# Match ids for three one-hot tables spread over the partitions by matmul, with an eight-slot match-id buffer and a shorter TensorE warm-up

A Trainium2 kernel in raw Bass, reviewed for correctness before it was run.

## The reference

~~~python
import numpy as np
import jax
import jax.numpy as jnp
def _softmax(x, axis=-1):
    return jax.nn.softmax(x, axis=axis)
def _gelu(x):
    return jax.nn.gelu(x, approximate=True)
def _silu(x):
    return jax.nn.silu(x)
def _sigmoid(x):
    return jax.nn.sigmoid(x)
def _layernorm(x, axis=-1, eps=1e-05):
    m = jnp.mean(x, axis=axis, keepdims=True)
    v = jnp.var(x, axis=axis, keepdims=True)
    return (x - m) / jnp.sqrt(v + eps)
def _scatter_add(tgt, idx, src, axis=0):
    return tgt.at[idx].add(src)
def _segment_sum(src, seg, n):
    return jax.ops.segment_sum(src, seg, n)
kernel_name = 'mk_dlrm_tower_d1_rec_r8_e23ac3'
def setup_inputs(seed: int=0):
    np.random.seed(seed)
    _w = jnp.asarray
    def _rec_inputs():
        import jax
        import jax.numpy as jnp
        _tk = jax.random.key(seed)
        ids = jnp.stack([jax.random.randint(jax.random.fold_in(_tk, 200 + f), (512,), 0, v, jnp.int32) for f, v in enumerate([12500, 1250, 12500, 1250, 12500, 12500, 125000, 12500, 12500, 1000, 1250, 1000, 12500, 1000, 12500, 12500, 1000, 1000, 1250, 1000, 1000, 1000, 1000, 1000, 1000, 1000])], axis=1)
        tbl_0 = 0.05 * jax.random.normal(jax.random.fold_in(_tk, 500 + 0), (12500, 128), jnp.float32)
        tbl_1 = 0.05 * jax.random.normal(jax.random.fold_in(_tk, 500 + 1), (1250, 128), jnp.float32)
        tbl_2 = 0.05 * jax.random.normal(jax.random.fold_in(_tk, 500 + 2), (12500, 128), jnp.float32)
        tbl_3 = 0.05 * jax.random.normal(jax.random.fold_in(_tk, 500 + 3), (1250, 128), jnp.float32)
        tbl_4 = 0.05 * jax.random.normal(jax.random.fold_in(_tk, 500 + 4), (12500, 128), jnp.float32)
        tbl_5 = 0.05 * jax.random.normal(jax.random.fold_in(_tk, 500 + 5), (12500, 128), jnp.float32)
        tbl_6 = 0.05 * jax.random.normal(jax.random.fold_in(_tk, 500 + 6), (125000, 128), jnp.float32)
        tbl_7 = 0.05 * jax.random.normal(jax.random.fold_in(_tk, 500 + 7), (12500, 128), jnp.float32)
        tbl_8 = 0.05 * jax.random.normal(jax.random.fold_in(_tk, 500 + 8), (12500, 128), jnp.float32)
        tbl_9 = 0.05 * jax.random.normal(jax.random.fold_in(_tk, 500 + 9), (1000, 128), jnp.float32)
        tbl_10 = 0.05 * jax.random.normal(jax.random.fold_in(_tk, 500 + 10), (1250, 128), jnp.float32)
        tbl_11 = 0.05 * jax.random.normal(jax.random.fold_in(_tk, 500 + 11), (1000, 128), jnp.float32)
        tbl_12 = 0.05 * jax.random.normal(jax.random.fold_in(_tk, 500 + 12), (12500, 128), jnp.float32)
        tbl_13 = 0.05 * jax.random.normal(jax.random.fold_in(_tk, 500 + 13), (1000, 128), jnp.float32)
        tbl_14 = 0.05 * jax.random.normal(jax.random.fold_in(_tk, 500 + 14), (12500, 128), jnp.float32)
        tbl_15 = 0.05 * jax.random.normal(jax.random.fold_in(_tk, 500 + 15), (12500, 128), jnp.float32)
        tbl_16 = 0.05 * jax.random.normal(jax.random.fold_in(_tk, 500 + 16), (1000, 128), jnp.float32)
        tbl_17 = 0.05 * jax.random.normal(jax.random.fold_in(_tk, 500 + 17), (1000, 128), jnp.float32)
        tbl_18 = 0.05 * jax.random.normal(jax.random.fold_in(_tk, 500 + 18), (1250, 128), jnp.float32)
        tbl_19 = 0.05 * jax.random.normal(jax.random.fold_in(_tk, 500 + 19), (1000, 128), jnp.float32)
        tbl_20 = 0.05 * jax.random.normal(jax.random.fold_in(_tk, 500 + 20), (1000, 128), jnp.float32)
        tbl_21 = 0.05 * jax.random.normal(jax.random.fold_in(_tk, 500 + 21), (1000, 128), jnp.float32)
        tbl_22 = 0.05 * jax.random.normal(jax.random.fold_in(_tk, 500 + 22), (1000, 128), jnp.float32)
        tbl_23 = 0.05 * jax.random.normal(jax.random.fold_in(_tk, 500 + 23), (1000, 128), jnp.float32)
        tbl_24 = 0.05 * jax.random.normal(jax.random.fold_in(_tk, 500 + 24), (1000, 128), jnp.float32)
        tbl_25 = 0.05 * jax.random.normal(jax.random.fold_in(_tk, 500 + 25), (1000, 128), jnp.float32)
        _rk = jax.random.fold_in(_tk, 7)
        r_dense_features = -0.000520686 + 1.00062 * jax.random.normal(jax.random.fold_in(_rk, 101), (512, 128), jnp.float32)
        W_top1 = 0.0405887 * jax.random.normal(jax.random.fold_in(_tk, 801), (607, 512), jnp.float32)
        W_top2 = 0.0441942 * jax.random.normal(jax.random.fold_in(_tk, 802), (512, 256), jnp.float32)
        W_top3 = 0.0625 * jax.random.normal(jax.random.fold_in(_tk, 803), (256, 1), jnp.float32)
        b_top1 = jnp.zeros((512,), jnp.float32)
        b_top2 = jnp.zeros((256,), jnp.float32)
        return (r_dense_features, ids, tbl_0, tbl_1, tbl_2, tbl_3, tbl_4, tbl_5, tbl_6, tbl_7, tbl_8, tbl_9, tbl_10, tbl_11, tbl_12, tbl_13, tbl_14, tbl_15, tbl_16, tbl_17, tbl_18, tbl_19, tbl_20, tbl_21, tbl_22, tbl_23, tbl_24, tbl_25, W_top1, b_top1, W_top2, b_top2, W_top3)
    r_dense_features, ids, tbl_0, tbl_1, tbl_2, tbl_3, tbl_4, tbl_5, tbl_6, tbl_7, tbl_8, tbl_9, tbl_10, tbl_11, tbl_12, tbl_13, tbl_14, tbl_15, tbl_16, tbl_17, tbl_18, tbl_19, tbl_20, tbl_21, tbl_22, tbl_23, tbl_24, tbl_25, W_top1, b_top1, W_top2, b_top2, W_top3 = _rec_inputs()
    def _L0_rec_setup():
        import jax, jax.numpy as jnp
        import numpy as np
        F = 26
        key = jax.random.key(seed)
        k1, k2 = jax.random.split(key)
        B, D = (2048, 128)
        dense_features = jax.random.normal(k1, (B, D), dtype=jnp.float32)
        sparse_features = jax.random.normal(k2, (B, F, D), dtype=jnp.float32)
        return {'dense_features': dense_features, 'sparse_features': sparse_features}
    _L0_rec_all = _L0_rec_setup()
    _L0_rec_in = {k: v for k, v in _L0_rec_all.items() if k in ()}
    del _L0_rec_all
    return {'r_dense_features': r_dense_features, 'ids': ids, 'tbl_0': tbl_0, 'tbl_1': tbl_1, 'tbl_2': tbl_2, 'tbl_3': tbl_3, 'tbl_4': tbl_4, 'tbl_5': tbl_5, 'tbl_6': tbl_6, 'tbl_7': tbl_7, 'tbl_8': tbl_8, 'tbl_9': tbl_9, 'tbl_10': tbl_10, 'tbl_11': tbl_11, 'tbl_12': tbl_12, 'tbl_13': tbl_13, 'tbl_14': tbl_14, 'tbl_15': tbl_15, 'tbl_16': tbl_16, 'tbl_17': tbl_17, 'tbl_18': tbl_18, 'tbl_19': tbl_19, 'tbl_20': tbl_20, 'tbl_21': tbl_21, 'tbl_22': tbl_22, 'tbl_23': tbl_23, 'tbl_24': tbl_24, 'tbl_25': tbl_25, 'W_top1': W_top1, 'b_top1': b_top1, 'W_top2': W_top2, 'b_top2': b_top2, 'W_top3': W_top3}
def reference(r_dense_features, ids, tbl_0, tbl_1, tbl_2, tbl_3, tbl_4, tbl_5, tbl_6, tbl_7, tbl_8, tbl_9, tbl_10, tbl_11, tbl_12, tbl_13, tbl_14, tbl_15, tbl_16, tbl_17, tbl_18, tbl_19, tbl_20, tbl_21, tbl_22, tbl_23, tbl_24, tbl_25, W_top1, b_top1, W_top2, b_top2, W_top3):
    import jax
    import jax.numpy as jnp
    def _L0_rec_ref(dense_features, sparse_features):
        import jax, jax.numpy as jnp
        import numpy as np
        F = 26
        B, D = dense_features.shape
        combined = jnp.concatenate((dense_features[:, None, :], sparse_features), axis=1)
        interactions = jnp.einsum('bfd,bgd->bfg', combined, combined)
        iu, ju = jnp.triu_indices(F + 1, k=1)
        interactions_flat = interactions[:, iu, ju]
        return jnp.concatenate((dense_features, interactions_flat), axis=1)
    e = jnp.stack([tbl_0[ids[:, 0]], tbl_1[ids[:, 1]], tbl_2[ids[:, 2]], tbl_3[ids[:, 3]], tbl_4[ids[:, 4]], tbl_5[ids[:, 5]], tbl_6[ids[:, 6]], tbl_7[ids[:, 7]], tbl_8[ids[:, 8]], tbl_9[ids[:, 9]], tbl_10[ids[:, 10]], tbl_11[ids[:, 11]], tbl_12[ids[:, 12]], tbl_13[ids[:, 13]], tbl_14[ids[:, 14]], tbl_15[ids[:, 15]], tbl_16[ids[:, 16]], tbl_17[ids[:, 17]], tbl_18[ids[:, 18]], tbl_19[ids[:, 19]], tbl_20[ids[:, 20]], tbl_21[ids[:, 21]], tbl_22[ids[:, 22]], tbl_23[ids[:, 23]], tbl_24[ids[:, 24]], tbl_25[ids[:, 25]]], axis=1)
    z = _L0_rec_ref(r_dense_features, e)
    z = z.reshape(z.shape[0], -1)
    h = jnp.concatenate([z, r_dense_features], axis=1)
    h = jnp.maximum(h @ W_top1 + b_top1, 0.0)
    h = jnp.maximum(h @ W_top2 + b_top2, 0.0)
    y = h @ W_top3
    return y
_drawn_inputs = setup_inputs
def setup_inputs(seed=0):
    import zlib
    import numpy as np
    out = dict(_drawn_inputs(seed))
    spreads = {'b_top1': (0.0, 0.1), 'b_top2': (0.0, 0.1)}
    factors = {}
    for name, (base, spread) in spreads.items():
        noise = np.random.default_rng([zlib.crc32(name.encode()), seed]).standard_normal(out[name].shape)
        drawn = base * np.exp(spread * noise) if base else spread * noise
        out[name] = jnp.asarray(drawn.astype(out[name].dtype))
    for name, factor in factors.items():
        out[name] = (out[name] * factor).astype(out[name].dtype)
    return out
~~~

## The kernel before

This version passed the check below.

~~~python
from contextlib import ExitStack
import numpy as np
import concourse.bass as bass
from concourse import mybir
F32 = mybir.dt.float32
F32R = mybir.dt.float32r
I32 = mybir.dt.int32
I16 = mybir.dt.int16
ALU = mybir.AluOpType
ACT = mybir.ActivationFunctionType
P = 128
BATCH = 512
TABLES = 26
SLOTS = TABLES + 1
D = 128
TILES = BATCH // P
N1, N2 = 512, 256
N1_BLOCKS, N2_BLOCKS = N1 // P, N2 // P
ONEHOT_TABLES = [9, 11, 13, 16, 17, 19, 20, 21, 22, 23, 24, 25]
ONEHOT_ROWS = 1000
CHUNKS_1H = 8
PARTS_1H = ONEHOT_ROWS // CHUNKS_1H
PART_PIECES = [slice(0, PARTS_1H // 16 * 16), slice(PARTS_1H // 16 * 16, PARTS_1H)]
NH = len(ONEHOT_TABLES)
FULL = 8
FIRST_TILE = [0] * FULL + [1] * (NH - FULL)
RAW = 4
IDS_GROUPS = [range(0, 1), range(1, 2), range(2, 4), range(4, 8), range(8, NH)]
IDS_GROUP = [g for g, group in enumerate(IDS_GROUPS) for i in group]
LO_EVERY = CHUNKS_1H // 2
IN_HALVES = 2
GATHER_TABLES = [t for t in range(TABLES) if t not in ONEHOT_TABLES] + ONEHOT_TABLES[FULL:]
NG = len(GATHER_TABLES)
SLOT_FEATURES = [0] + [t + 1 for t in GATHER_TABLES] + [t + 1 for t in ONEHOT_TABLES[:FULL]]
ONEHOT_SLOT = [SLOT_FEATURES.index(t + 1) for t in ONEHOT_TABLES]
GATHERED = [NG] + [NG - (NH - FULL)] * (TILES - 1)
FIRST_ROW = [sum(GATHERED[:t]) for t in range(TILES)]
def slot_groups(t):
    sizes = [4, 4, 4, 4, 2] if t == 0 else [4, 4, 4, 2] if t < TILES - 1 else [4, 4, 4, 1, 1]
    assert sum(sizes) == GATHERED[t]
    starts = [1 + sum(sizes[:g]) for g in range(len(sizes))]
    return [range(a, a + n) for a, n in zip(starts, sizes)]
GROUPS = [slot_groups(t) for t in range(TILES)]
QUAD = 32
QUADS = P // QUAD
COLUMNS = 2
PAIR = 2
GRAM_FILLS = 4
FILL = QUAD // GRAM_FILLS
ROW = SLOTS * QUAD
COLUMN_ROWS = P // COLUMNS // PAIR
EMB_ORDER = np.arange(BATCH).reshape(TILES, PAIR, COLUMNS, QUAD).transpose(0, 2, 3, 1).reshape(BATCH)
LANES = SLOTS - 1
HALF_LANES = LANES // 2
CHUNKS = 3
STEPS = (SLOTS + 1) // 2
RUNS = STEPS // CHUNKS
PAIR_READS = [(0, LANES, RUNS, 0, CHUNKS, 0, 1),
              (LANES * RUNS, HALF_LANES, 1, 0, 2, 0, STEPS - 1),
              (LANES * RUNS, HALF_LANES, 1, 2, 1, HALF_LANES, STEPS - 1)]
PAIR_PARTS = LANES * RUNS + HALF_LANES
PAIR_LOADS = QUADS + len(PAIR_READS) - 1
def pair_rows():
    place = {}
    for part, lanes, runs, chunk, chunks, i, k in PAIR_READS:
        for lane, run, c in np.ndindex(lanes, runs, chunks):
            place[(chunk + c, part + lane * runs + run)] = \
                divmod((SLOTS + 1) * (i + lane) + k + run * chunks + c, SLOTS)
    rows = [place[(c, p)] for c in range(CHUNKS) for p in range(PAIR_PARTS)]
    assert len({frozenset(r) for r in rows}) == len(rows) == SLOTS * (SLOTS - 1) // 2
    return rows
PAIR_ROWS = pair_rows()
ORDER = [("onehot", 0), ("onehot", 1), ("onehot", 2), ("transpose", 0, 0), ("onehot", 3), ("transpose", 0, 1),
         ("onehot", 4), ("transpose", 0, 2), ("onehot", 5), ("transpose", 0, 3), ("onehot", 6), ("transpose", 0, 4),
         ("onehot", 7), ("transpose", 1, 0), ("transpose", 1, 1), ("gram", 0), ("onehot", 8),
         ("onehot", 9), ("transpose", 1, 2), ("onehot", 10), ("transpose", 1, 3), ("transpose", 2, 0),
         ("onehot", 11), ("transpose", 2, 1), ("gram", 1), ("dense", 0), ("layer1", 0, 0), ("layer1", 0, 1),
         ("transpose", 2, 2), ("transpose", 2, 3), ("layer2", 0), ("dense", 1),
         ("gram", 2), ("layer3", 0), ("transpose", 3, 0),
         ("layer1", 1, 0), ("layer1", 1, 1), ("transpose", 3, 1), ("layer2", 1), ("transpose", 3, 2), ("dense", 2),
         ("transpose", 3, 3), ("transpose", 3, 4), ("layer3", 1),
         ("gram", 3), ("layer1", 2, 0), ("layer1", 2, 1), ("layer2", 2), ("dense", 3), ("layer3", 2),
         ("layer1", 3, 0), ("layer1", 3, 1), ("layer2", 3), ("layer3", 3)]
DENSE_PLACED_AFTER = ("onehot", 4)
UNITS = [s for s in ORDER if s[0] in ("onehot", "transpose")]
UNIT_OF = {s: u for u, s in enumerate(UNITS)}
WARM_UP = 8
def units_before_gram(t):
    needed = [s for s in UNITS if (FIRST_TILE[s[1]] if s[0] == "onehot" else s[1]) <= t]
    assert all(ORDER.index(s) < ORDER.index(("gram", t)) for s in needed)
    return max(UNIT_OF[s] for s in needed) + 1
def bank_turn(step):
    return [s for s in UNITS if s[0] == step[0]].index(step)
def units_before_reuse(step):
    kind = [s for s in UNITS if s[0] == step[0]]
    turn = kind.index(step)
    return UNIT_OF[kind[turn - 2]] + 1 if turn >= 2 else 0
def dlrm_tower(nc, dense, ids, onehot_ids, tables, w_pairs, w_dense, b1, w2, b2, w3, out):
    scratch = nc.dram_tensor("pair_scratch", [TILES * QUADS * COLUMN_ROWS * ROW], F32, kind="Internal").ap()
    with ExitStack() as ctx:
        def sb(name, shape, dt=F32):
            return ctx.enter_context(nc.sbuf_tensor(name, shape, dt))
        def sem(name):
            return ctx.enter_context(nc.semaphore(name))
        emb = sb("emb", [P, BATCH // PAIR, SLOTS, PAIR])
        dense_sb = sb("dense_sb", [P, BATCH])
        rows = sb("rows", [P, sum(GATHERED), D])
        gather_ids = sb("gather_ids", [P, TILES, NG], I32)
        match_ids = sb("match_ids", [P, NH, BATCH], I16)
        table_raw = sb("table_raw", [PARTS_1H, RAW, CHUNKS_1H * D])
        table_hi = sb("table_hi", [PARTS_1H, 2, CHUNKS_1H * D], F32R)
        table_lo = sb("table_lo", [PARTS_1H, 2, CHUNKS_1H * D], F32R)
        onehot = sb("onehot", [PARTS_1H, 2, CHUNKS_1H, BATCH], F32R)
        row_numbers_int = sb("row_numbers_int", [PARTS_1H, CHUNKS_1H], I32)
        row_numbers = sb("row_numbers", [PARTS_1H, CHUNKS_1H])
        act_warm_up = sb("act_warm_up", [PARTS_1H, 1])
        identity = sb("identity", [P, P])
        gram_rows = sb("gram_rows", [P, 2, PAIR, ROW])
        pairs = sb("pairs", [PAIR_PARTS, TILES, QUADS * CHUNKS * QUAD])
        w1_pairs = sb("w1_pairs", [PAIR_PARTS, CHUNKS, N1])
        w1_dense_parts = sb("w1_dense_parts", [P, 2, N1])
        w1_dense = sb("w1_dense", [P, N1])
        w2_sb = sb("w2_sb", [P, N1_BLOCKS, N2])
        w3_sb = sb("w3_sb", [P, N2_BLOCKS])
        b1_sb = sb("b1_sb", [P, N1_BLOCKS])
        b2_sb = sb("b2_sb", [P, N2_BLOCKS])
        hidden1 = sb("hidden1", [P, 2, N1_BLOCKS, P])
        hidden2 = sb("hidden2", [P, 2, N2_BLOCKS, P])
        y_sb = sb("y_sb", [1, BATCH])
        def psum(name):
            return ctx.enter_context(nc.psum_tensor(name, [P, 512], F32))
        onehot_bank = [psum(f"onehot_bank{i}") for i in range(2)]
        transpose_bank = [psum(f"transpose_bank{i}") for i in range(2)]
        gram_bank = [psum(f"gram_bank{i}") for i in range(2)]
        layer1_bank = [psum(f"layer1_bank{i}") for i in range(2)]
        hi_mirror = layer1_bank
        layer2_bank = onehot_bank
        def served(i):
            return slice(FIRST_TILE[i] * P, BATCH)
        def bank_of(step):
            return (onehot_bank if step[0] == "onehot" else transpose_bank)[bank_turn(step) % 2]
        def layer1_psum(n):
            return layer1_bank[n // 2][:, (n % 2) * P:(n % 2 + 1) * P]
        def layer2_psum(m):
            return layer2_bank[m][:, (TILES - 1) * P:]
        def y_psum(t):
            return layer2_bank[t == TILES - 1][0:1, t % (TILES - 1) * P:(t % (TILES - 1) + 1) * P]
        ids_loaded = sem("ids_loaded")
        dense_loaded = sem("dense_loaded")
        dense_placed = sem("dense_placed")
        match_ids_loaded = [sem(f"match_ids_loaded{g}") for g in range(len(IDS_GROUPS))]
        table_loaded = [sem(f"table_loaded{i}") for i in range(NH)]
        second_half_loaded = [sem(f"second_half_loaded{i}") for i in range(IN_HALVES)]
        dense_weights_loaded = sem("dense_weights_loaded")
        pair_weights_loaded = sem("pair_weights_loaded")
        weights23_loaded = sem("weights23_loaded")
        identity_zeroed = sem("identity_zeroed")
        identity_ready = sem("identity_ready")
        row_numbers_made = sem("row_numbers_made")
        row_numbers_ready = sem("row_numbers_ready")
        gathered = {(t, g): sem(f"gathered{t}_{g}") for t in range(TILES) for g in range(len(GROUPS[t]))}
        hi_ready = sem("hi_ready")
        hi_mirrored = sem("hi_mirrored")
        lo_halves = sem("lo_halves")
        onehot_ready = sem("onehot_ready")
        w1_dense_ready = sem("w1_dense_ready")
        unit_filled = sem("unit_filled")
        unit_copied = sem("unit_copied")
        gram_filled = sem("gram_filled")
        gram_copied_act = sem("gram_copied_act")
        gram_copied_dve = sem("gram_copied_dve")
        place_stored = {(t, j): sem(f"place_stored{t}_{j}") for t in range(TILES) for j in range(PAIR)}
        pool_pairs_loaded = sem("pool_pairs_loaded")
        act_pairs_loaded = sem("act_pairs_loaded")
        pairs_loaded = [sem(f"pairs_loaded{t}") for t in range(TILES)]
        layer1_filled = sem("layer1_filled")
        hidden1_act = sem("hidden1_act")
        hidden1_dve = sem("hidden1_dve")
        layer2_filled = sem("layer2_filled")
        hidden2_act = sem("hidden2_act")
        hidden2_dve = sem("hidden2_dve")
        y_filled = sem("y_filled")
        y_copied = sem("y_copied")
        out_stored = sem("out_stored")
        block = ctx.enter_context(nc.Block())
        width = CHUNKS_1H * D
        def table_pieces(i):
            return [slice(0, width // 2), slice(width // 2, width)] if i < IN_HALVES else [slice(0, width)]
        def hi_done(i, half=1):
            return sum(len(table_pieces(n)) for n in range(i)) + (half + 1 if i < IN_HALVES else 1)
        def copied_by_act(fill):
            return fill < GRAM_FILLS or fill % 2 == 0
        def gram_copied(fill):
            by_act = copied_by_act(fill)
            return (gram_copied_act if by_act else gram_copied_dve,
                    sum(copied_by_act(f) == by_act for f in range(fill + 1)))
        def wait_tile_copied(queue, t):
            queue.wait_ge(*gram_copied(GRAM_FILLS * (t + 1) - 2))
            queue.wait_ge(*gram_copied(GRAM_FILLS * (t + 1) - 1))
        def store_place(queue, t, place):
            size = COLUMNS * COLUMN_ROWS * ROW
            start = (t * PAIR + place) * size
            queue.dma_start(scratch[start:start + size].rearrange("(p x) -> p x", x=ROW),
                            gram_rows[place::PAIR, t % 2, place, :]).then_inc(place_stored[(t, place)], 16)
        def pair_source(t, q, i, k):
            return (t * QUADS + q) * COLUMN_ROWS * ROW + ((SLOTS + 1) * i + k) * QUAD
        def pair_place(t, part, parts, chunk, chunks):
            dst = pairs[part:part + parts, t, :].rearrange("i (q x) -> i q x", q=QUADS)
            return dst[:, :, chunk * QUAD:(chunk + chunks) * QUAD]
        def load_quad(queue, t, q, loaded):
            part, lanes, runs, chunk, chunks, i, k = PAIR_READS[0]
            source = bass.AP(scratch.tensor, pair_source(t, q, i, k),
                             [[(SLOTS + 1) * QUAD, lanes], [chunks * QUAD, runs], [1, chunks * QUAD]])
            queue.dma_start(pair_place(t, part, lanes * runs, chunk, chunks)[:, q, :], source).then_inc(loaded, 16)
        def load_last_step(queue, t, loaded, part, lanes, runs, chunk, chunks, i, k):
            source = bass.AP(scratch.tensor, pair_source(t, 0, i, k),
                             [[(SLOTS + 1) * QUAD, lanes], [COLUMN_ROWS * ROW, QUADS], [1, chunks * QUAD]])
            queue.dma_start(pair_place(t, part, lanes * runs, chunk, chunks), source).then_inc(loaded, 16)
        @block.sync
        def _(sp):
            def load_match_ids(g):
                group = IDS_GROUPS[g]
                part = onehot_ids[:, group[0] * BATCH:(group[-1] + 1) * BATCH]
                sp.dma_start(match_ids[:, group[0]:group[-1] + 1, :], part.to_broadcast([P, len(group) * BATCH])) \
                  .then_inc(match_ids_loaded[g], 16)
            def load_table(i):
                if i >= RAW:
                    sp.wait_ge(lo_halves, 2 * (i - RAW + 1))
                source = tables[ONEHOT_TABLES[i]].rearrange("(p c) d -> p (c d)", c=CHUNKS_1H)
                for half, loaded in zip(table_pieces(i), [table_loaded[i]] + second_half_loaded[i:i + 1]):
                    for parts in PART_PIECES:
                        sp.dma_start(table_raw[parts, i % RAW, half], source[parts, half]).then_inc(loaded, 16)
            sp.dma_start(gather_ids[:, :, :], ids).then_inc(ids_loaded, 16)
            for i in range(NH):
                if i == IDS_GROUPS[IDS_GROUP[i]][0]:
                    load_match_ids(IDS_GROUP[i])
                load_table(i)
                if i == 4:
                    sp.dma_start(dense_sb[:, :], dense).then_inc(dense_loaded, 16)
            sp.dma_start(w1_dense_parts[:, :, :], w_dense).then_inc(dense_weights_loaded, 16)
            sp.dma_start(w1_pairs[:, :, :], w_pairs).then_inc(pair_weights_loaded, 16)
            sp.dma_start(b1_sb[:, :], b1).then_inc(pair_weights_loaded, 16)
            sp.dma_start(w2_sb[:, :, :], w2).then_inc(weights23_loaded, 16)
            sp.dma_start(b2_sb[:, :], b2).then_inc(weights23_loaded, 16)
            sp.dma_start(w3_sb[:, :], w3).then_inc(weights23_loaded, 16)
            for t in range(TILES):
                wait_tile_copied(sp, t)
                if t < TILES - 1:
                    for place in range(PAIR):
                        store_place(sp, t, place)
                    for place in range(PAIR):
                        sp.wait_ge(place_stored[(t, place)], 16)
                        for q in range(place * COLUMNS, (place + 1) * COLUMNS):
                            load_quad(sp, t, q, pairs_loaded[t])
                    load_last_step(sp, t, pairs_loaded[t], *PAIR_READS[1])
                    load_last_step(sp, t, pairs_loaded[t], *PAIR_READS[2])
                else:
                    store_place(sp, t, 0)
                    sp.wait_ge(place_stored[(t, 0)], 16)
                    load_quad(sp, t, 0, pairs_loaded[t])
                    sp.wait_ge(place_stored[(t, 1)], 16)
                    load_quad(sp, t, 3, pairs_loaded[t])
            sp.wait_ge(y_copied, 2)
            sp.dma_start(out.rearrange("n one -> one n"), y_sb[:, :]).then_inc(out_stored, 16)
            sp.wait_ge(out_stored, 16)
        @block.gpsimd
        def _(pool):
            nc.gpsimd.iota(row_numbers_int[:, :], pattern=[[1, CHUNKS_1H]], base=0,
                           channel_multiplier=CHUNKS_1H).then_inc(row_numbers_made, 1)
            nc.gpsimd.memset(identity[:, :], 0.0).then_inc(identity_zeroed, 1)
            pool.wait_ge(identity_zeroed, 1)
            nc.gpsimd.affine_select(out=identity[:, :], in_=identity[:, :], compare_op=ALU.not_equal,
                                    fill=1.0, base=0, pattern=[[-1, P]], channel_multiplier=1) \
                     .then_inc(identity_ready, 1)
            pool.wait_ge(ids_loaded, 16)
            for t in range(TILES):
                for g, group in enumerate(GROUPS[t]):
                    for slot in group:
                        pool.indirect_dma_start(
                            rows[:, FIRST_ROW[t] + slot - 1, :], None, tables[GATHER_TABLES[slot - 1]],
                            bass.IndirectOffsetOnAxis(ap=gather_ids[:, t, slot - 1:slot], axis=0),
                        ).then_inc(gathered[(t, g)], 16)
            t = TILES - 1
            wait_tile_copied(pool, t)
            store_place(pool, t, 1)
            pool.wait_ge(place_stored[(t, 1)], 16)
            load_quad(pool, t, 2, pool_pairs_loaded)
        @block.tensor
        def _(pe):
            def fill_onehot(i):
                step = ("onehot", i)
                bank = bank_of(step)
                if units_before_reuse(step):
                    pe.wait_ge(unit_copied, units_before_reuse(step))
                pe.wait_ge(hi_ready, hi_done(i, 0))
                for c in range(CHUNKS_1H):
                    if i < IN_HALVES and c == CHUNKS_1H // 2:
                        pe.wait_ge(hi_ready, hi_done(i))
                    pe.wait_ge(onehot_ready, i * CHUNKS_1H + c + 1)
                    nc.tensor.matmul(bank[:, served(i)], table_hi[:, i % 2, c * D:(c + 1) * D],
                                     onehot[:, i % 2, c, served(i)], start=(c == 0), stop=False)
                pe.wait_ge(lo_halves, 2 * (i + 1))
                for c in range(CHUNKS_1H):
                    last = nc.tensor.matmul(bank[:, served(i)], table_lo[:, i % 2, c * D:(c + 1) * D],
                                            onehot[:, i % 2, c, served(i)],
                                            start=False, stop=(c == CHUNKS_1H - 1))
                last.then_inc(unit_filled, 1)
            def fill_transpose(t, g):
                step = ("transpose", t, g)
                bank = bank_of(step)
                if units_before_reuse(step):
                    pe.wait_ge(unit_copied, units_before_reuse(step))
                pe.wait_ge(gathered[(t, g)], 16 * len(GROUPS[t][g]))
                for n, slot in enumerate(GROUPS[t][g]):
                    last = nc.tensor.transpose(bank[:, n * P:(n + 1) * P], rows[:, FIRST_ROW[t] + slot - 1, :], identity[:, :])
                last.then_inc(unit_filled, 1)
            def fill_gram(t):
                pe.wait_ge(unit_copied, units_before_gram(t))
                if t == 0:
                    pe.wait_ge(dense_placed, 1)
                for fill in range(GRAM_FILLS * t, GRAM_FILLS * (t + 1)):
                    if fill >= 2:
                        pe.wait_ge(*gram_copied(fill - 2))
                    for n in range(FILL):
                        for column in range(COLUMNS):
                            pair = (t * P + column * P // COLUMNS) // PAIR + (fill % GRAM_FILLS) * FILL + n
                            vectors = emb[:, pair, :, :].rearrange("d b j -> d (b j)")
                            last = nc.tensor.matmul(
                                gram_bank[fill % 2][column * P // COLUMNS:column * P // COLUMNS + PAIR * SLOTS,
                                                    n * PAIR * SLOTS:(n + 1) * PAIR * SLOTS],
                                vectors, vectors, start=True, stop=True)
                    last.then_inc(gram_filled, 1)
            def fill_dense(t):
                if t == 0:
                    pe.wait_ge(w1_dense_ready, 1)
                    pe.wait_ge(dense_loaded, 16)
                for n in range(N1_BLOCKS):
                    if t >= 1 and n % 2 == 0:
                        pe.wait_ge((hidden1_act, hidden1_dve)[n // 2], t)
                    nc.tensor.matmul(layer1_psum(n), w1_dense[:, n * P:(n + 1) * P], dense_sb[:, t * P:(t + 1) * P],
                                     start=(n % 2 == 0), stop=False, skip_group_check=True)
            def fill_layer1(t, half):
                if t == 0:
                    pe.wait_ge(pair_weights_loaded, 32)
                if t < TILES - 1:
                    pe.wait_ge(pairs_loaded[t], 16 * PAIR_LOADS)
                else:
                    pe.wait_ge(pairs_loaded[t], 32)
                    pe.wait_ge(pool_pairs_loaded, 16)
                    pe.wait_ge(act_pairs_loaded, 48)
                moving = pairs[:, t, :].rearrange("i (q c s) -> i c q s", q=QUADS, c=CHUNKS)
                for n in range(2 * half, 2 * half + 2):
                    for c in range(CHUNKS):
                        last = nc.tensor.matmul(layer1_psum(n), w1_pairs[:, c, n * P:(n + 1) * P], moving[:, c],
                                                start=False, stop=(c == CHUNKS - 1), skip_group_check=True)
                last.then_inc(layer1_filled, 1)
            def fill_layer2(t):
                if t == 0:
                    pe.wait_ge(weights23_loaded, 48)
                for half in range(2):
                    pe.wait_ge((hidden1_act, hidden1_dve)[half], t + 1)
                    for m in range(N2_BLOCKS):
                        if t >= 1 and half == 0:
                            pe.wait_ge((hidden2_act, hidden2_dve)[m], t)
                        for n in (2 * half, 2 * half + 1):
                            last = nc.tensor.matmul(layer2_psum(m), w2_sb[:, n, m * P:(m + 1) * P],
                                                    hidden1[:, t % 2, n, :],
                                                    start=(n == 0), stop=(n == N1_BLOCKS - 1))
                        if half == 1:
                            last.then_inc(layer2_filled, 1)
            def fill_layer3(t):
                if t == TILES - 1:
                    pe.wait_ge(hidden2_dve, t + 1)
                for m in range(N2_BLOCKS):
                    pe.wait_ge((hidden2_act, hidden2_dve)[m], t + 1)
                    last = nc.tensor.matmul(y_psum(t), w3_sb[:, m:m + 1], hidden2[:, t % 2, m, :],
                                            start=(m == 0), stop=(m == N2_BLOCKS - 1))
                last.then_inc(y_filled, 1)
            pe.wait_ge(identity_ready, 1)
            for n in range(WARM_UP):
                nc.tensor.matmul(gram_bank[n % 2][:, n // 2 % 4 * P:(n // 2 % 4 + 1) * P], identity[:, :],
                                 identity[:, :], start=True, stop=True)
            for step in ORDER:
                if step[0] == "onehot":
                    fill_onehot(step[1])
                elif step[0] == "transpose":
                    fill_transpose(step[1], step[2])
                elif step[0] == "gram":
                    fill_gram(step[1])
                elif step[0] == "dense":
                    fill_dense(step[1])
                elif step[0] == "layer1":
                    fill_layer1(step[1], step[2])
                elif step[0] == "layer2":
                    fill_layer2(step[1])
                else:
                    fill_layer3(step[1])
        def gram_to_rows(engine, copy, fill):
            t, part = divmod(fill, GRAM_FILLS)
            engine.wait_ge(gram_filled, fill + 1)
            if t >= 2 and part < 2:
                for place in range(PAIR):
                    engine.wait_ge(place_stored[(t - 2, place)], 16)
            rows_of_tile = gram_rows[:, t % 2, :, :].rearrange("p j (b n) -> p j b n", n=QUAD)
            return copy(rows_of_tile[:, :, :, part * FILL:(part + 1) * FILL],
                        gram_bank[fill % 2][:, 0:FILL * PAIR * SLOTS].rearrange("p (n b j) -> p j b n", j=PAIR, b=SLOTS))
        @block.scalar
        def _(act):
            def convert_piece(i, half, loaded):
                act.wait_ge(loaded, 16 * len(PART_PIECES))
                if i >= 2:
                    act.wait_ge(unit_filled, UNIT_OF[("onehot", i - 2)] + 1)
                nc.scalar.copy(table_hi[:, i % 2, half], table_raw[:, i % RAW, half]).then_inc(hi_ready, 1)
            def convert_table(i):
                convert_piece(i, slice(0, width), table_loaded[i])
            def mirror(i, half):
                if i >= 1:
                    act.wait_ge(lo_halves, 2 * (i - 1) + half + 1)
                act.wait_ge(hi_ready, hi_done(i, half))
                nc.scalar.copy(hi_mirror[half][0:PARTS_1H, :],
                               table_hi[:, i % 2, half * width // 2:(half + 1) * width // 2].bitcast(F32)) \
                         .then_inc(hi_mirrored, 1)
            act.wait_ge(row_numbers_ready, 1)
            nc.scalar.activation(act_warm_up[:, :], row_numbers[:, 0:1], ACT.Identity)
            for half, loaded in enumerate((table_loaded[0], second_half_loaded[0])):
                convert_piece(0, table_pieces(0)[half], loaded)
                mirror(0, half)
            convert_piece(1, table_pieces(1)[0], table_loaded[1])
            mirror(1, 0)
            convert_piece(1, table_pieces(1)[1], second_half_loaded[1])
            for step in ORDER:
                if step[0] == "onehot":
                    i = step[1]
                    if i + 1 < NH:
                        mirror(i + 1, 1)
                    act.wait_ge(unit_filled, UNIT_OF[step] + 1)
                    if i + 2 < NH and i != FULL - 1:
                        convert_table(i + 2)
                    nc.scalar.copy(emb[:, FIRST_TILE[i] * P // PAIR:, ONEHOT_SLOT[i], :],
                                   bank_of(step)[:, served(i)].rearrange("d (n j) -> d n j", j=PAIR)) \
                             .then_inc(unit_copied, 1)
                    if i + 2 < NH and i == FULL - 1:
                        convert_table(i + 2)
                    if i + 2 < NH:
                        mirror(i + 2, 0)
                    if step == DENSE_PLACED_AFTER:
                        act.wait_ge(dense_loaded, 16)
                        for place in range(PAIR):
                            last = nc.scalar.copy(
                                emb[:, :, 0, place].rearrange("d (t c n) -> d t c n", t=TILES, n=QUAD),
                                dense_sb[:, :].rearrange("d (t j c n) -> d t j c n", t=TILES, j=PAIR, n=QUAD)[:, :, place])
                        last.then_inc(dense_placed, 1)
                elif step[0] == "transpose":
                    _, t, g = step
                    slots = GROUPS[t][g]
                    act.wait_ge(unit_filled, UNIT_OF[step] + 1)
                    nc.scalar.copy(
                        emb[:, t * P // PAIR:(t + 1) * P // PAIR, slots[0]:slots[-1] + 1, :].rearrange("d s n j -> d n s j"),
                        bank_of(step)[:, 0:len(slots) * P].rearrange("d (n s j) -> d n s j", s=P // PAIR, j=PAIR),
                    ).then_inc(unit_copied, 1)
                elif step[0] == "gram":
                    t = step[1]
                    for fill in range(GRAM_FILLS * t, GRAM_FILLS * (t + 1)):
                        if copied_by_act(fill):
                            gram_to_rows(act, nc.scalar.copy, fill).then_inc(gram_copied_act, 1)
                elif step[0] == "layer1" and step[2] == 0:
                    t = step[1]
                    if t == 0:
                        act.wait_ge(pair_weights_loaded, 32)
                    act.wait_ge(layer1_filled, 2 * t + 1)
                    if t >= 2:
                        act.wait_ge(layer2_filled, 2 * (t - 1))
                    for n in (0, 1):
                        last = nc.scalar.activation(hidden1[:, t % 2, n, :], layer1_psum(n), ACT.Relu,
                                                    bias=b1_sb[:, n:n + 1])
                    last.then_inc(hidden1_act, 1)
                    if t == TILES - 2:
                        act.wait_ge(place_stored[(TILES - 1, 0)], 16)
                        load_quad(act, TILES - 1, 1, act_pairs_loaded)
                        act.wait_ge(place_stored[(TILES - 1, 1)], 16)
                        for read in PAIR_READS[1:]:
                            load_last_step(act, TILES - 1, act_pairs_loaded, *read)
                elif step[0] == "layer2":
                    t = step[1]
                    if t == 0:
                        act.wait_ge(weights23_loaded, 48)
                    act.wait_ge(layer2_filled, 2 * t + 1)
                    if t >= 2:
                        act.wait_ge(y_filled, t - 1)
                    nc.scalar.activation(hidden2[:, t % 2, 0, :], layer2_psum(0), ACT.Relu,
                                         bias=b2_sb[:, 0:1]).then_inc(hidden2_act, 1)
        @block.vector
        def _(dve):
            dve.wait_ge(row_numbers_made, 1)
            nc.vector.tensor_copy(row_numbers[:, :], row_numbers_int[:, :]).then_inc(row_numbers_ready, 1)
            dve.wait_ge(row_numbers_ready, 1)
            for i in range(NH):
                dve.wait_ge(match_ids_loaded[IDS_GROUP[i]], 16)
                if i >= 2:
                    dve.wait_ge(unit_filled, UNIT_OF[("onehot", i - 2)] + 1)
                for c in range(CHUNKS_1H):
                    nc.vector.tensor_scalar(onehot[:, i % 2, c, served(i)], match_ids[0:PARTS_1H, i, served(i)],
                                            row_numbers[:, c:c + 1], None, ALU.is_equal).then_inc(onehot_ready, 1)
                    if c % LO_EVERY == LO_EVERY - 1:
                        half = c // LO_EVERY
                        dve.wait_ge(hi_mirrored, 2 * i + half + 1)
                        piece = slice(half * width // 2, (half + 1) * width // 2)
                        nc.vector.tensor_tensor(table_lo[:, i % 2, piece], table_raw[:, i % RAW, piece],
                                                hi_mirror[half][0:PARTS_1H, :], ALU.subtract).then_inc(lo_halves, 1)
                if i == NH - 1:
                    dve.wait_ge(dense_weights_loaded, 16)
                    nc.vector.tensor_tensor(w1_dense[:, :], w1_dense_parts[:, 0, :], w1_dense_parts[:, 1, :],
                                            ALU.add).then_inc(w1_dense_ready, 1)
            for step in ORDER:
                if step[0] == "gram":
                    for fill in range(GRAM_FILLS * step[1], GRAM_FILLS * (step[1] + 1)):
                        if not copied_by_act(fill):
                            gram_to_rows(dve, nc.vector.tensor_copy, fill).then_inc(gram_copied_dve, 1)
                elif step[0] == "layer1" and step[2] == 1:
                    t = step[1]
                    if t == 0:
                        dve.wait_ge(pair_weights_loaded, 32)
                    dve.wait_ge(layer1_filled, 2 * t + 2)
                    if t >= 2:
                        dve.wait_ge(layer2_filled, 2 * (t - 1))
                    for n in (2, 3):
                        last = nc.vector.tensor_scalar(hidden1[:, t % 2, n, :], layer1_psum(n), b1_sb[:, n:n + 1], 0.0,
                                                       ALU.add, ALU.max)
                    last.then_inc(hidden1_dve, 1)
                elif step[0] == "layer2":
                    t = step[1]
                    if t == 0:
                        dve.wait_ge(weights23_loaded, 48)
                    dve.wait_ge(layer2_filled, 2 * t + 2)
                    if t >= 2:
                        dve.wait_ge(y_filled, t - 1)
                    nc.vector.tensor_scalar(hidden2[:, t % 2, 1, :], layer2_psum(1), b2_sb[:, 1:2], 0.0,
                                            ALU.add, ALU.max).then_inc(hidden2_dve, 1)
            dve.wait_ge(hidden2_act, TILES)
            dve.wait_ge(y_filled, TILES - 1)
            nc.vector.tensor_copy(y_sb[:, 0:(TILES - 1) * P], layer2_bank[0][0:1, 0:(TILES - 1) * P]).then_inc(y_copied, 1)
            dve.wait_ge(y_filled, TILES)
            nc.vector.tensor_copy(y_sb[:, (TILES - 1) * P:], y_psum(TILES - 1)).then_inc(y_copied, 1)
def kernel(**inputs):
    import concourse.bacc as bacc
    from concourse.bass_utils import run_bass_kernel_spmd
    pair_of = {p: n for n, p in enumerate(zip(*np.triu_indices(SLOTS, k=1)))}
    w1 = np.asarray(inputs["W_top1"])
    w_rows = [D + pair_of[tuple(sorted((SLOT_FEATURES[a], SLOT_FEATURES[b])))]
              for a, b in PAIR_ROWS]
    ids = np.asarray(inputs["ids"])[EMB_ORDER]
    gather_ids = np.ascontiguousarray(ids[:, GATHER_TABLES])
    arrays = {
        "dense": np.ascontiguousarray(np.asarray(inputs["r_dense_features"]).T),
        "ids": np.ascontiguousarray(gather_ids.reshape(TILES, P, NG).transpose(1, 0, 2)),
        "onehot_ids": np.ascontiguousarray(ids.T[ONEHOT_TABLES].astype(np.int16).reshape(1, -1)),
        "w_pairs": np.ascontiguousarray(w1[w_rows].reshape(CHUNKS, PAIR_PARTS, N1).transpose(1, 0, 2)),
        "w_dense": np.stack([w1[:D], w1[-D:]], axis=1),
        "b1": np.ascontiguousarray(np.asarray(inputs["b_top1"]).reshape(N1_BLOCKS, P).T),
        "w2": np.ascontiguousarray(np.asarray(inputs["W_top2"]).reshape(N1_BLOCKS, P, N2).transpose(1, 0, 2)),
        "b2": np.ascontiguousarray(np.asarray(inputs["b_top2"]).reshape(N2_BLOCKS, P).T),
        "w3": np.ascontiguousarray(np.asarray(inputs["W_top3"]).reshape(N2_BLOCKS, P).T),
    }
    tables = {f"tbl_{n}": np.asarray(inputs[f"tbl_{n}"]) for n in range(TABLES)}
    nc = bacc.Bacc("TRN2", target_bir_lowering=False, num_devices=1)
    def dram(name, a):
        return nc.dram_tensor(name, a.shape, mybir.dt.from_np(a.dtype), kind="ExternalInput").ap()
    given = {name: dram(name, a) for name, a in arrays.items()}
    given["tables"] = [dram(name, a) for name, a in tables.items()]
    given["out"] = nc.dram_tensor("y", (BATCH, 1), F32, kind="ExternalOutput").ap()
    dlrm_tower(nc, **given)
    result = run_bass_kernel_spmd(nc, [{**arrays, **tables}], core_ids=[0])
    return result.results[0]["y"]
~~~

## The change

The change replaces the broadcast DMAs of match ids for one-hot tables 1 to 3 with one small load of three id rows. VectorE converts the rows to float32r, and three selector matmuls spread them over 128 partitions. ScalarE copies each result into `match_ids` as int16. `match_ids` shrinks to eight slots, with tables 8 to 11 reusing slots 0 to 3, and the three spreading matmuls take the place of three warm-up matmuls.

~~~diff
--- before.py
+++ after.py
@@ -24,10 +24,13 @@
 NH = len(ONEHOT_TABLES)
 FULL = 8
 FIRST_TILE = [0] * FULL + [1] * (NH - FULL)
 RAW = 4
-IDS_GROUPS = [range(0, 1), range(1, 2), range(2, 4), range(4, 8), range(8, NH)]
-IDS_GROUP = [g for g, group in enumerate(IDS_GROUPS) for i in group]
+IDS_GROUPS = [range(0, 1), range(4, 8), range(8, NH)]
+IDS_GROUP = {i: g for g, group in enumerate(IDS_GROUPS) for i in group}
+ROW_TABLES = range(1, 4)
+NR = len(ROW_TABLES)
+MATCH_BUFFERS = 8
 LO_EVERY = CHUNKS_1H // 2
 IN_HALVES = 2
 GATHER_TABLES = [t for t in range(TABLES) if t not in ONEHOT_TABLES] + ONEHOT_TABLES[FULL:]
 NG = len(GATHER_TABLES)
@@ -83,9 +86,9 @@
          ("layer1", 3, 0), ("layer1", 3, 1), ("layer2", 3), ("layer3", 3)]
 DENSE_PLACED_AFTER = ("onehot", 4)
 UNITS = [s for s in ORDER if s[0] in ("onehot", "transpose")]
 UNIT_OF = {s: u for u, s in enumerate(UNITS)}
-WARM_UP = 8
+WARM_UP = 5
 def units_before_gram(t):
     needed = [s for s in UNITS if (FIRST_TILE[s[1]] if s[0] == "onehot" else s[1]) <= t]
     assert all(ORDER.index(s) < ORDER.index(("gram", t)) for s in needed)
     return max(UNIT_OF[s] for s in needed) + 1
@@ -94,9 +97,9 @@
 def units_before_reuse(step):
     kind = [s for s in UNITS if s[0] == step[0]]
     turn = kind.index(step)
     return UNIT_OF[kind[turn - 2]] + 1 if turn >= 2 else 0
-def dlrm_tower(nc, dense, ids, onehot_ids, tables, w_pairs, w_dense, b1, w2, b2, w3, out):
+def dlrm_tower(nc, dense, ids, onehot_ids, tables, w_pairs, w_dense, b1, w2, b2, w3, row_ids, out):
     scratch = nc.dram_tensor("pair_scratch", [TILES * QUADS * COLUMN_ROWS * ROW], F32, kind="Internal").ap()
     with ExitStack() as ctx:
         def sb(name, shape, dt=F32):
             return ctx.enter_context(nc.sbuf_tensor(name, shape, dt))
@@ -105,9 +108,11 @@
         emb = sb("emb", [P, BATCH // PAIR, SLOTS, PAIR])
         dense_sb = sb("dense_sb", [P, BATCH])
         rows = sb("rows", [P, sum(GATHERED), D])
         gather_ids = sb("gather_ids", [P, TILES, NG], I32)
-        match_ids = sb("match_ids", [P, NH, BATCH], I16)
+        match_ids = sb("match_ids", [P, MATCH_BUFFERS, BATCH], I16)
+        row_ids_real = sb("row_ids_real", [NR, BATCH], F32R)
+        selector = sb("selector", [NR, NR, P], F32R)
         table_raw = sb("table_raw", [PARTS_1H, RAW, CHUNKS_1H * D])
         table_hi = sb("table_hi", [PARTS_1H, 2, CHUNKS_1H * D], F32R)
         table_lo = sb("table_lo", [PARTS_1H, 2, CHUNKS_1H * D], F32R)
         onehot = sb("onehot", [PARTS_1H, 2, CHUNKS_1H, BATCH], F32R)
@@ -126,15 +131,17 @@
         b2_sb = sb("b2_sb", [P, N2_BLOCKS])
         hidden1 = sb("hidden1", [P, 2, N1_BLOCKS, P])
         hidden2 = sb("hidden2", [P, 2, N2_BLOCKS, P])
         y_sb = sb("y_sb", [1, BATCH])
+        row_ids_int = hidden1[0:NR, 0, :, :].rearrange("r n p -> r (n p)").bitcast(I32)
         def psum(name):
             return ctx.enter_context(nc.psum_tensor(name, [P, 512], F32))
         onehot_bank = [psum(f"onehot_bank{i}") for i in range(2)]
         transpose_bank = [psum(f"transpose_bank{i}") for i in range(2)]
         gram_bank = [psum(f"gram_bank{i}") for i in range(2)]
         layer1_bank = [psum(f"layer1_bank{i}") for i in range(2)]
         hi_mirror = layer1_bank
+        row_ids_bank = [transpose_bank[0], transpose_bank[1], gram_bank[0]]
         layer2_bank = onehot_bank
         def served(i):
             return slice(FIRST_TILE[i] * P, BATCH)
         def bank_of(step):
@@ -158,8 +165,13 @@
         identity_ready = sem("identity_ready")
         row_numbers_made = sem("row_numbers_made")
         row_numbers_ready = sem("row_numbers_ready")
         gathered = {(t, g): sem(f"gathered{t}_{g}") for t in range(TILES) for g in range(len(GROUPS[t]))}
+        row_ids_loaded = sem("row_ids_loaded")
+        selector_ready = sem("selector_ready")
+        row_ids_ready = sem("row_ids_ready")
+        row_ids_spread = sem("row_ids_spread")
+        match_ids_copied = sem("match_ids_copied")
         hi_ready = sem("hi_ready")
         hi_mirrored = sem("hi_mirrored")
         lo_halves = sem("lo_halves")
         onehot_ready = sem("onehot_ready")
@@ -220,9 +232,12 @@
         def _(sp):
             def load_match_ids(g):
                 group = IDS_GROUPS[g]
                 part = onehot_ids[:, group[0] * BATCH:(group[-1] + 1) * BATCH]
-                sp.dma_start(match_ids[:, group[0]:group[-1] + 1, :], part.to_broadcast([P, len(group) * BATCH])) \
+                buffers = slice(group[0] % MATCH_BUFFERS, group[-1] % MATCH_BUFFERS + 1)
+                if group[0] >= MATCH_BUFFERS:
+                    sp.wait_ge(onehot_ready, (group[-1] - MATCH_BUFFERS + 1) * CHUNKS_1H)
+                sp.dma_start(match_ids[:, buffers, :], part.to_broadcast([P, len(group) * BATCH])) \
                   .then_inc(match_ids_loaded[g], 16)
             def load_table(i):
                 if i >= RAW:
                     sp.wait_ge(lo_halves, 2 * (i - RAW + 1))
@@ -230,10 +245,12 @@
                 for half, loaded in zip(table_pieces(i), [table_loaded[i]] + second_half_loaded[i:i + 1]):
                     for parts in PART_PIECES:
                         sp.dma_start(table_raw[parts, i % RAW, half], source[parts, half]).then_inc(loaded, 16)
             sp.dma_start(gather_ids[:, :, :], ids).then_inc(ids_loaded, 16)
+            load_match_ids(0)
+            sp.dma_start(row_ids_int[:, :], row_ids).then_inc(row_ids_loaded, 16)
             for i in range(NH):
-                if i == IDS_GROUPS[IDS_GROUP[i]][0]:
+                if i in (4, 8):
                     load_match_ids(IDS_GROUP[i])
                 load_table(i)
                 if i == 4:
                     sp.dma_start(dense_sb[:, :], dense).then_inc(dense_loaded, 16)
@@ -309,15 +326,18 @@
                 step = ("transpose", t, g)
                 bank = bank_of(step)
                 if units_before_reuse(step):
                     pe.wait_ge(unit_copied, units_before_reuse(step))
+                else:
+                    pe.wait_ge(match_ids_copied, NR)
                 pe.wait_ge(gathered[(t, g)], 16 * len(GROUPS[t][g]))
                 for n, slot in enumerate(GROUPS[t][g]):
                     last = nc.tensor.transpose(bank[:, n * P:(n + 1) * P], rows[:, FIRST_ROW[t] + slot - 1, :], identity[:, :])
                 last.then_inc(unit_filled, 1)
             def fill_gram(t):
                 pe.wait_ge(unit_copied, units_before_gram(t))
                 if t == 0:
+                    pe.wait_ge(match_ids_copied, NR)
                     pe.wait_ge(dense_placed, 1)
                 for fill in range(GRAM_FILLS * t, GRAM_FILLS * (t + 1)):
                     if fill >= 2:
                         pe.wait_ge(*gram_copied(fill - 2))
@@ -379,8 +399,13 @@
             pe.wait_ge(identity_ready, 1)
             for n in range(WARM_UP):
                 nc.tensor.matmul(gram_bank[n % 2][:, n // 2 % 4 * P:(n // 2 % 4 + 1) * P], identity[:, :],
                                  identity[:, :], start=True, stop=True)
+            pe.wait_ge(selector_ready, 1)
+            pe.wait_ge(row_ids_ready, 1)
+            for r in range(NR):
+                nc.tensor.matmul(row_ids_bank[r][:, :], selector[:, r, :], row_ids_real[:, :],
+                                 start=True, stop=True).then_inc(row_ids_spread, 1)
             for step in ORDER:
                 if step[0] == "onehot":
                     fill_onehot(step[1])
                 elif step[0] == "transpose":
@@ -421,11 +446,17 @@
                                table_hi[:, i % 2, half * width // 2:(half + 1) * width // 2].bitcast(F32)) \
                          .then_inc(hi_mirrored, 1)
             act.wait_ge(row_numbers_ready, 1)
             nc.scalar.activation(act_warm_up[:, :], row_numbers[:, 0:1], ACT.Identity)
+            def copy_match_ids(r):
+                act.wait_ge(row_ids_spread, r + 1)
+                nc.scalar.copy(match_ids[:, ROW_TABLES[r], :], row_ids_bank[r][:, :]).then_inc(match_ids_copied, 1)
+            copy_match_ids(0)
             for half, loaded in enumerate((table_loaded[0], second_half_loaded[0])):
                 convert_piece(0, table_pieces(0)[half], loaded)
                 mirror(0, half)
+            for r in range(1, NR):
+                copy_match_ids(r)
             convert_piece(1, table_pieces(1)[0], table_loaded[1])
             mirror(1, 0)
             convert_piece(1, table_pieces(1)[1], second_half_loaded[1])
             for step in ORDER:
@@ -492,15 +523,23 @@
         @block.vector
         def _(dve):
             dve.wait_ge(row_numbers_made, 1)
             nc.vector.tensor_copy(row_numbers[:, :], row_numbers_int[:, :]).then_inc(row_numbers_ready, 1)
+            dve.wait_ge(identity_ready, 1)
+            nc.vector.tensor_copy(selector[:, :, :], identity[0:NR, 0:NR].unsqueeze(2).to_broadcast([NR, NR, P])) \
+                     .then_inc(selector_ready, 1)
+            dve.wait_ge(row_ids_loaded, 16)
+            nc.vector.tensor_copy(row_ids_real[:, :], row_ids_int[:, :]).then_inc(row_ids_ready, 1)
             dve.wait_ge(row_numbers_ready, 1)
             for i in range(NH):
-                dve.wait_ge(match_ids_loaded[IDS_GROUP[i]], 16)
+                if i in ROW_TABLES:
+                    dve.wait_ge(match_ids_copied, i - ROW_TABLES[0] + 1)
+                else:
+                    dve.wait_ge(match_ids_loaded[IDS_GROUP[i]], 16)
                 if i >= 2:
                     dve.wait_ge(unit_filled, UNIT_OF[("onehot", i - 2)] + 1)
                 for c in range(CHUNKS_1H):
-                    nc.vector.tensor_scalar(onehot[:, i % 2, c, served(i)], match_ids[0:PARTS_1H, i, served(i)],
+                    nc.vector.tensor_scalar(onehot[:, i % 2, c, served(i)], match_ids[0:PARTS_1H, i % MATCH_BUFFERS, served(i)],
                                             row_numbers[:, c:c + 1], None, ALU.is_equal).then_inc(onehot_ready, 1)
                     if c % LO_EVERY == LO_EVERY - 1:
                         half = c // LO_EVERY
                         dve.wait_ge(hi_mirrored, 2 * i + half + 1)
@@ -553,8 +592,9 @@
     arrays = {
         "dense": np.ascontiguousarray(np.asarray(inputs["r_dense_features"]).T),
         "ids": np.ascontiguousarray(gather_ids.reshape(TILES, P, NG).transpose(1, 0, 2)),
         "onehot_ids": np.ascontiguousarray(ids.T[ONEHOT_TABLES].astype(np.int16).reshape(1, -1)),
+        "row_ids": np.ascontiguousarray(ids.T[[ONEHOT_TABLES[i] for i in ROW_TABLES]]),
         "w_pairs": np.ascontiguousarray(w1[w_rows].reshape(CHUNKS, PAIR_PARTS, N1).transpose(1, 0, 2)),
         "w_dense": np.stack([w1[:D], w1[-D:]], axis=1),
         "b1": np.ascontiguousarray(np.asarray(inputs["b_top1"]).reshape(N1_BLOCKS, P).T),
         "w2": np.ascontiguousarray(np.asarray(inputs["W_top2"]).reshape(N1_BLOCKS, P, N2).transpose(1, 0, 2)),
~~~

## The check

The check is the build for the chip, then a run in the instruction-level simulator with its race detector on. The run must end, and the outputs must be finite and agree with the reference within bounds. The ways it can end:

A. it passes
B. a data race: two accesses to the same memory (SBUF, PSUM or DRAM) that nothing orders, a PSUM bank conflict among them
C. a semaphore race: a wait that different increments can meet, or an increment or clear that is not ordered with a wait and can change what the wait sees
D. deadlock or hang: instructions wait on each other for ever, whether the build finds the cycle, the simulator stops, or the run times out
E. NaN or inf turns up in an output or on the way
F. wrong values: finite, but they differ from the reference by more than the check allows
G. a read of memory that was never written or still holds another tile's data, or an access out of bounds
H. the build refuses the kernel: no space, an operand or instruction that the hardware rules do not allow, or a check of the builder such as low-precision accumulation
I. the chip stops the program with an error

## The review, before the run

**Least trusted place: `WARM_UP = 5` and what the gram copies read.** `gram_to_rows` reads `gram_bank[fill % 2][:, 0:FILL * PAIR * SLOTS]`, which is all 128 partitions and columns 0–431. The gram matmuls write `PAIR * SLOTS` = 54 partitions from 0 and from 64, so partitions 54–63 and 118–127 are never a gram output. Only earlier writes can have filled them.

With eight warm-up matmuls, `gram_bank[n % 2][:, n // 2 % 4 * P:...]` covered slices 0–3 of both banks on all partitions. With five:
- Bank 0 gets n = 0, 2, 4. The third spreading matmul then fills all 512 columns (`row_ids_bank` ends in `gram_bank[0]`).
- Bank 1 gets n = 1, 3 only, so columns 0–255.

No other instruction writes `gram_bank[1]`. At fill 1, ScalarE (`copied_by_act`: fill < 4) therefore reads columns 256–431 on those 20 partitions, which were never written. By the Trainium skill's page "PSUM — Partial Sum Buffer", a matmul leaves data untouched on the inactive partitions of a quadrant, so the gram matmuls do not repair this. The simulator holds NaN there.

The garbage would not reach y. `store_place` stores it, but the pair loads reach at most element block 28·25 + 13 = 713, which is row 26 of a column's 32. Rows 27–31 are never fetched. The fault is the read itself, and NaN in `gram_rows`, rather than a wrong y.

**Match-id slots.** Tables 4–7 use slots 4–7 and tables 8–11 use slots 0–3. The reload waits `onehot_ready` ≥ (11−8+1)·8 = 32, meaning tables 0–3 are fully compared. ScalarE's writes to slots 1–3 precede those compares through `match_ids_copied`. SP has already waited `lo_halves` ≥ 8 in `load_table(7)`, so the new wait adds no cycle. Safe.

**PSUM reuse.** The two transpose banks and gram bank 0 are read by ScalarE before reuse. Transpose turns 0 and 1 take the new `else` and wait `match_ids_copied` ≥ 3, and `fill_gram(0)` waits the same. Warm-up and spreading matmuls on bank 0 are both TensorE, in order. Safe.

**`row_ids_int` over `hidden1`.** The DMA writes it, and VectorE reads it after `row_ids_loaded` ≥ 16. The first layer 1 results go there after `layer1_filled`, which TensorE raises after its own wait on `row_ids_ready`. Ordered.

**Deadlock.** VectorE makes the selector and rows before its table loop, TensorE spreads before `ORDER`, and ScalarE copies row 0 before converting table 0. Rows 1 and 2 are copied before `mirror(1, 0)`. No wait points backwards.

**Semaphores.** Each new semaphore has one incrementing source. `row_ids_spread` reaches 3 and its waits are 1, 2, 3. `match_ids_copied` reaches 3. The total is about 83 of 256.

**Space.** `match_ids` gives back 4096 bytes per partition; `row_ids_real` and `selector` take 2048 + 1536. The total shrinks by 512 bytes.

**Values.** `selector[k, r, m]` is identity[k, r], so the product is row r exactly. Ids below 1000 survive float32r rounding and the int16 cast. `row_ids` uses the same `EMB_ORDER` ids and the tables `ROW_TABLES` names. Safe.

**Build.** The float32r operands are written by VectorE as float32r, start at partition 0, and fill one bank. A contraction of three partitions and an int16 ScalarE output are new here, but nothing shown forbids them.

Chances: A 7%, B 3%, C 1%, D 1%, E 23%, F 1%, G 60%, H 3%, I 1%.

Forecast: G.

## The result

The version read memory that it had not written, or went out of bounds.

~~~text
RuntimeError: Attempt to read data for psum tensor gram_bank1 (id: 6) accessed memory that's partially uninitialized
~~~

## The repair

A later version passed the same check. Against the failing version:

~~~diff
--- before.py
+++ after.py
@@ -87,7 +87,7 @@
 DENSE_PLACED_AFTER = ("onehot", 4)
 UNITS = [s for s in ORDER if s[0] in ("onehot", "transpose")]
 UNIT_OF = {s: u for u, s in enumerate(UNITS)}
-WARM_UP = 5
+WARM_UP = 8
 def units_before_gram(t):
     needed = [s for s in UNITS if (FIRST_TILE[s[1]] if s[0] == "onehot" else s[1]) <= t]
     assert all(ORDER.index(s) < ORDER.index(("gram", t)) for s in needed)
@@ -140,7 +140,7 @@
         gram_bank = [psum(f"gram_bank{i}") for i in range(2)]
         layer1_bank = [psum(f"layer1_bank{i}") for i in range(2)]
         hi_mirror = layer1_bank
-        row_ids_bank = [transpose_bank[0], transpose_bank[1], gram_bank[0]]
+        row_ids_bank = [transpose_bank[0], transpose_bank[1], onehot_bank[1]]
         layer2_bank = onehot_bank
         def served(i):
             return slice(FIRST_TILE[i] * P, BATCH)
@@ -304,11 +304,19 @@
             load_quad(pool, t, 2, pool_pairs_loaded)
         @block.tensor
         def _(pe):
+            def spread_row_ids():
+                pe.wait_ge(selector_ready, 1)
+                pe.wait_ge(row_ids_ready, 1)
+                for r in range(NR):
+                    nc.tensor.matmul(row_ids_bank[r][:, :], selector[:, r, :], row_ids_real[:, :],
+                                     start=True, stop=True).then_inc(row_ids_spread, 1)
             def fill_onehot(i):
                 step = ("onehot", i)
                 bank = bank_of(step)
                 if units_before_reuse(step):
                     pe.wait_ge(unit_copied, units_before_reuse(step))
+                elif i == 1:
+                    pe.wait_ge(match_ids_copied, NR)
                 pe.wait_ge(hi_ready, hi_done(i, 0))
                 for c in range(CHUNKS_1H):
                     if i < IN_HALVES and c == CHUNKS_1H // 2:
@@ -336,7 +344,6 @@
             def fill_gram(t):
                 pe.wait_ge(unit_copied, units_before_gram(t))
                 if t == 0:
-                    pe.wait_ge(match_ids_copied, NR)
                     pe.wait_ge(dense_placed, 1)
                 for fill in range(GRAM_FILLS * t, GRAM_FILLS * (t + 1)):
                     if fill >= 2:
@@ -398,13 +405,10 @@
                 last.then_inc(y_filled, 1)
             pe.wait_ge(identity_ready, 1)
             for n in range(WARM_UP):
+                if n == WARM_UP // 2:
+                    spread_row_ids()
                 nc.tensor.matmul(gram_bank[n % 2][:, n // 2 % 4 * P:(n // 2 % 4 + 1) * P], identity[:, :],
                                  identity[:, :], start=True, stop=True)
-            pe.wait_ge(selector_ready, 1)
-            pe.wait_ge(row_ids_ready, 1)
-            for r in range(NR):
-                nc.tensor.matmul(row_ids_bank[r][:, :], selector[:, r, :], row_ids_real[:, :],
-                                 start=True, stop=True).then_inc(row_ids_spread, 1)
             for step in ORDER:
                 if step[0] == "onehot":
                     fill_onehot(step[1])
~~~

## Which parts matter

Each of these was run through the same check:

- only the part of the repair at lines 90 to 90 (from `WARM_UP = 5`) of the failing version: passed the check
- only the part of the repair at lines 143 to 143 (from `row_ids_bank = [transpose_bank[0], transpose_bank[1], gram_bank[0]]`) of the failing version: read memory that it had not written, or went out of bounds, as before
- only the part of the repair at lines 307 to 307 (from `def fill_onehot(i):`) of the failing version: read memory that it had not written, or went out of bounds, as before
- only the part of the repair at lines 312 to 312 (from `pe.wait_ge(hi_ready, hi_done(i, 0))`) of the failing version: read memory that it had not written, or went out of bounds, as before
- only the part of the repair at lines 339 to 339 (from `pe.wait_ge(match_ids_copied, NR)`) of the failing version: read memory that it had not written, or went out of bounds, as before

## Why

The fault is in `WARM_UP = 5`. It shrinks a loop that did a second job: filling the gram banks on all 128 partitions.

**What is read.** Each gram copy reads `gram_bank[fill % 2][:, 0:FILL * PAIR * SLOTS]`. That is 128 partitions and 8 · 2 · 27 = 432 columns. The gram matmuls write `PAIR * SLOTS` = 54 partitions, starting at `column * P // COLUMNS`, so at 0 and at 64. Partitions 54–63 and 118–127 are read but never a gram output. Only earlier matmuls into the same bank can have filled them.

**What had filled them.** Warm-up matmul n writes bank `n % 2`, 128-column slice `n // 2 % 4`, on all partitions.
- With 8: n = 1, 3, 5, 7 fill slices 0–3 of bank 1, and n = 0, 2, 4, 6 do the same for bank 0.
- With 5: n = 1, 3 fill only columns 0–255 of bank 1. n = 0, 2, 4 fill columns 0–383 of bank 0, and the third spreading matmul then covers all 512 columns of bank 0.

So bank 0 is whole, and bank 1 lacks columns 256–431 on those 20 partitions. Fill 0 reads bank 0. Fill 1, on ScalarE because `fill < GRAM_FILLS`, is the first read of bank 1. This matches the tool: "Attempt to read data for psum tensor gram_bank1 (id: 6) accessed memory that's partially uninitialized".

**What removes it.** `WARM_UP = 8` alone passed the check. Bank 1 needs n = 7 for columns 384–431, so by the arithmetic 6 or 7 would still leave a gap (not run).

It gives the bytes a defined value. It does not change which bytes are read. Those bytes do not reach y either way: partitions 54–63 and 118–127 become rows 27–31 of each column's 32 rows in `scratch`, and the pair loads stop at block 28 · 25 + 13 = 713, in row 26.

**What does not remove it.** Four parts run alone still read unwritten memory:
- `row_ids_bank` ending in `onehot_bank[1]`. By itself this also takes the full cover away from `gram_bank[0]`, whose columns 384–431 are then unwritten on the same 20 partitions. The result is given only as the same kind of failure, so which bank that run named is not shown.
- The helper `spread_row_ids`, which nothing calls when it is added alone.
- The wait for `i == 1` in `fill_onehot`.
- The removed wait in `fill_gram`.

The helper serves the call in the middle of the warm-up. The other three belong together as a move of the third spread to another bank: the new wait guards `onehot_bank[1]`, and the old one in `fill_gram` is not needed. Calling the spread in the middle of the warm-up was not run alone. The run of line 90 alone passed without it.

**Not settled.** The message names neither the instruction nor the columns. Fill 1 and columns 256–431 come from the code. Copying only the 54 written partitions of each half, and storing only those rows in `store_place`, would remove the dependence on the warm-up (not run); narrowing the copy alone would leave `store_place` reading rows of `gram_rows` that nothing wrote.

## On a chip

On a chip this would probably do no harm. By the page "PSUM — Partial Sum Buffer" of the Trainium skill, nothing resets PSUM data within a process, so the copy would pick up whatever earlier work left there (zeros in a fresh process), and by the code's addresses those rows are stored to `scratch` but never loaded. This rests on that page and on the address arithmetic; no chip run is shown.

## The review in hindsight

The review forecast G and named the line, the bank and the columns. The deciding step was to set the extent of the read in `gram_to_rows` against every writer of the bank: "The gram matmuls write `PAIR * SLOTS` = 54 partitions from 0 and from 64". It then counted the warm-up trips by parity of n.

It also saw that the third spreading matmul covers bank 0, which agrees with the tool naming `gram_bank1`. The run of line 90 alone bears out the cause.

One sentence is loose: "No other instruction writes `gram_bank[1]`." The gram matmuls write it too; within the columns that are read, the statement holds for the 20 partitions they miss. The 23% left on E fits with "The simulator holds NaN there"; the simulator refused the read of unwritten PSUM instead.

## What to carry to other kernels

Before shortening or moving a warm-up or filler loop, find out whether its writes are what makes a later, wider read legal. Compare the full partition and column extent of each PSUM read with the union of the writes that come before it, separately for each bank of a rotating pair. Replacement work of the same length does not replace that cover unless it covers the same partitions and columns of the same banks: here the new matmul filled bank 0 and left bank 1 short.
